# A change to a kernel

A Trainium2 kernel in Tile for eight cores. Each change is traced through the code before it is run; then its result is given, and at the end why.

## The inputs

From the reference program:

~~~python
kernel_name = 'mk_macaron_d1_jaxref_r8_36e828'
~~~

The reference program's inputs, by name, type and shape, before any split over the cores:

~~~text
L0_attn_x: bfloat16 [4, 1024, 128]
L0_attn_W_qkv: bfloat16 [128, 128]
L0_attn_W_o: bfloat16 [128, 128]
L0_ffn_ln_g: bfloat16 [128]
L0_ffn_ln_b: bfloat16 [128]
L0_ffn_router_w: bfloat16 [128, 8]
L0_ffn_eg: bfloat16 [8, 128]
L0_ffn_eb: bfloat16 [8, 128]
L0_ffn_W1: bfloat16 [8, 128, 512]
L0_ffn_b1: bfloat16 [8, 512]
L0_ffn_W2: bfloat16 [8, 128, 512]
L0_ffn_b2: bfloat16 [8, 512]
L0_ffn_Wo: bfloat16 [8, 512, 128]
L0_ffn_bo: bfloat16 [8, 128]
~~~

## The kernel

This version passes the check below.

~~~python
import concourse.bass as bass
import concourse.tile as tile
from concourse import mybir
from concourse.dve_ops import TENSOR_ADD_SAT, TENSOR_MUL_SAT
from concourse.libnrt import (
    PhysicalAddress,
    get_dma_mask_from_physical,
    logical_to_physical_core_id,
)
from concourse.kernels.custom_comms.operand import DstId, remote_transfer
A = mybir.ActivationFunctionType
OP = mybir.AluOpType
F32 = mybir.dt.float32
F32R = mybir.dt.float32r
BF = mybir.dt.bfloat16
F16 = mybir.dt.float16
EPS = 1e-5
NE = 8
G8 = [list(range(8))]
ISQ = 1.0 / 8.0**0.5
def input_shard_spec():
    return {
        "L0_attn_x": (("core_a", "core_b"), "hbm", None),
        "L0_attn_W_qkv": ("hbm", None),
    }
def send(tc, cc, sem, target, src, slot, neng, only=None):
    for arm in tc.SwitchCoreId([mybir.EngineType.Pool], n=512):
        rank = arm.logical % 8
        tgt = target(rank)
        if tgt is None:
            continue
        dst = logical_to_physical_core_id(arm.logical - rank + tgt, arm.node_id_4, trn_type="TRN2")
        pa = PhysicalAddress.from_phys(dst)
        mask = get_dma_mask_from_physical(arm.pa.phys, dst)
        engines = [e for e in range(16) if mask >> e & 1]
        engines = engines[(rank * neng) % len(engines):][:neng] if neng < len(engines) else engines
        cc.remote_dma_fused(
            [
                remote_transfer(
                    dst_ids=[DstId(rid=pa.rid, pnc=pa.pnc)],
                    dma_engine_mask=sum(1 << e for e in engines),
                    remote_sem=sem.sem,
                    src=src,
                    dst=slot(rank),
                )
            ]
        )
def kernel(tc, ins, outs):
    nc = tc.nc
    x_in, w_qkv, w_o = ins["L0_attn_x"], ins["L0_attn_W_qkv"], ins["L0_attn_W_o"]
    g_in, b_in, r_in = ins["L0_ffn_ln_g"], ins["L0_ffn_ln_b"], ins["L0_ffn_router_w"]
    eg_in, eb_in = ins["L0_ffn_eg"], ins["L0_ffn_eb"]
    w1_in, b1_in, w2_in, b2_in = ins["L0_ffn_W1"], ins["L0_ffn_b1"], ins["L0_ffn_W2"], ins["L0_ffn_b2"]
    wo_in, bo_in = ins["L0_ffn_Wo"], ins["L0_ffn_bo"]
    out = outs[0]
    with tc.sbuf_pool(name="const", bufs=1) as cp:
        def ct(shape, dt, name):
            return cp.tile(shape, dt, name=name)
        xb = ct([128, 4, 128], BF, "xb")
        nc.sync.dma_start(out=xb[:], in_=x_in[0].rearrange("(p c) d -> p c d", c=4))
        gb = ct([128, 2, 128], BF, "gb")
        nc.scalar.dma_start(out=gb[:, 0, :], in_=g_in[:].partition_broadcast(128))
        nc.scalar.dma_start(out=gb[:, 1, :], in_=b_in[:].partition_broadcast(128))
        stage = ct([88, 128], BF, "stage")
        nc.sync.dma_start(out=stage[64:72, :], in_=eg_in[:, :])
        nc.sync.dma_start(out=stage[72:80, :], in_=eb_in[:, :])
        nc.scalar.dma_start(out=stage[32:64, :], in_=b2_in.rearrange("e (c h) -> (e c) h", h=128))
        nc.sync.dma_start(out=stage[0:32, :], in_=b1_in.rearrange("e (c h) -> (e c) h", h=128))
        rt = ct([128, NE], BF, "rt")
        nc.scalar.dma_start(out=rt[:], in_=r_in[:, :])
        nc.sync.dma_start(out=stage[80:88, :], in_=bo_in[:, :])
        b1row = ct([128, NE * 4, 128], BF, "b1row")
        nc.vector.memset(b1row[:], 0.0)
        nc.scalar.dma_start(out=b1row[0:1], in_=b1_in.rearrange("(o e) (c h) -> o (e c) h", o=1, h=128))
        mhalf = ct([128, 4], F32, "mhalf")
        nc.vector.memset(mhalf[:], -0.5)
        warm = ct([128, 1], F32, "warm")
        nc.vector.memset(warm[:], 0.0)
        nc.scalar.activation(warm[:], warm[:], A.Silu)
        ident = ct([128, 128], F32, "ident")
        nc.vector.memset(ident[:], 0.0)
        nc.gpsimd.affine_select(out=ident[:], in_=ident[:], compare_op=OP.not_equal, fill=1.0, base=0, pattern=[[-1, 128]], channel_multiplier=1)
        identb = ct([128, 128], BF, "identb")
        nc.vector.tensor_copy(identb[:], ident[:])
        identh = ct([128, 128], F16, "identh")
        nc.vector.tensor_copy(identh[:], ident[:])
        identr = ct([128, 128], F32R, "identr")
        nc.vector.tensor_copy(identr[:], ident[:])
        ones = ct([128, 512], BF, "ones")
        nc.vector.memset(ones[:], 1.0)
        lim = ct([128, 2], F32, "lim")
        nc.vector.memset(lim[:, 0:1], 1e4)
        nc.vector.memset(lim[:, 1:2], -1e4)
        hmask = ct([128, 2], F32, "hmask")
        nc.vector.memset(hmask[:], 0.0)
        for k in range(4):
            nc.vector.memset(hmask[32 * k : 32 * k + 32, k % 2 : k % 2 + 1], 1.0)
        neg20 = ct([128, 1], F32, "neg20")
        nc.vector.memset(neg20[:], -20.0)
        gbf = ct([128, 2, 128], F32, "gbf")
        nc.vector.tensor_copy(gbf[:], gb[:])
        rtf = ct([128, NE], F32, "rtf")
        nc.vector.tensor_copy(rtf[:], rt[:])
        x0 = ct([128, 4, 128], F32, "x0")
        nc.vector.tensor_copy(x0[:], xb[:])
        b2c = ct([128, 32], F32, "b2c")
        b2r = ct([128, 32], F32, "b2r")
        ege = ct([128, 24], F32, "ege")
        gdram = {t: nc.dram_tensor("gates" + t, [NE, 4, 128], F32) for t in "12"}
        with tc.psum_pool(name="ps0", bufs=1) as pp:
            st = pp.tile([128, 88], BF, name="st")
            nc.tensor.transpose(st[:], stage[:], identb[0:88, 0:88])
            nc.vector.tensor_copy(ege[:], st[:, 64:88])
            nc.vector.tensor_copy(b2r[:], st[:, 32:64])
            nc.vector.tensor_scalar(b2c[:], st[:, 32:64], 20.0, None, op0=OP.add)
        def stats(wp, src, tag):
            mv = wp.tile([128, 4, 2], F32, name="mv" + tag)
            for c in range(4):
                bs = wp.tile([128, 6], F32, name=f"bs{c}")
                nc.vector.bn_stats(bs[:], src[:, c, :])
                nc.vector.bn_aggr(mv[:, c, :], bs[:])
            return mv
        def rstd(wp, mv, s1, s2, tag):
            v = wp.tile([128, 4], F32, name="v" + tag)
            nc.vector.tensor_scalar(v[:], mv[:, :, 1], s1, s2, op0=OP.mult, op1=OP.add)
            r = wp.tile([128, 4], F32, name="r" + tag)
            nc.gpsimd.tensor_tensor(r[:], v[:], mhalf[:], op=OP.pow)
            return r
        def normalize(dst, src, mv, r):
            for c in range(4):
                nc.vector.tensor_scalar(dst[:, c, :], src[:, c, :], mv[:, c, 0:1], r[:, c : c + 1], op0=OP.subtract, op1=OP.mult)
        def load_weights(lo, hi):
            for e in range(lo, hi):
                nc.gpsimd.dma_start(out=w2[:, e, :], in_=w2_in[e])
                nc.gpsimd.dma_start(out=w1[:, e, :], in_=w1_in[e])
                nc.gpsimd.dma_start(out=wo[:, e], in_=wo_in[e].rearrange("(c h) d -> h c d", h=128))
        def ffn(xsrc, acc, tag):
            with tc.sbuf_pool(name="f" + tag, bufs=1) as wp, tc.sbuf_pool(name="fw" + tag, bufs=3) as hp, tc.sbuf_pool(name="fy" + tag, bufs=4) as yp_:
                xeT = [wp.tile([128, 512], F32R, name=f"xe{e}") for e in range(NE)]
                G = wp.tile([128, NE, 512], F32, name="G")
                accT = wp.tile([128, 512], F32, name="accT")
                if tag == "1":
                    load_weights(0, 1)
                with tc.psum_pool(name="pr" + tag, bufs=1) as pp:
                    mv = stats(wp, xsrc, "a")
                    r = rstd(wp, mv, 1.0 + EPS, EPS * EPS, "a")
                    xf = wp.tile([128, 4, 128], F32, name="xf")
                    xc = wp.tile([128, 4, 128], F32, name="xc")
                    for c in range(4):
                        nc.vector.scalar_tensor_tensor(xc[:, c, :], xsrc[:, c, :], mv[:, c, 0:1], gbf[:, 0, :], op0=OP.subtract, op1=OP.mult)
                    for c in range(4):
                        nc.vector.scalar_tensor_tensor(xf[:, c, :], xc[:, c, :], r[:, c : c + 1], gbf[:, 1, :], op0=OP.mult, op1=OP.add)
                    mv2 = stats(wp, xf, "b")
                    r2 = rstd(wp, mv2, 1.0, EPS, "b")
                    if tag == "1":
                        load_weights(1, NE)
                    z = wp.tile([128, 4, 128], F32, name="z")
                    normalize(z, xf, mv2, r2)
                    zps = pp.tile([128, 512], F32, name="zps")
                    xps = pp.tile([128, 512], F32, name="xps")
                    for c in range(4):
                        nc.tensor.transpose(xps[:, c * 128 : c * 128 + 128], xf[:, c, :], ident[:])
                    for c in range(4):
                        nc.tensor.transpose(zps[:, c * 128 : c * 128 + 128], z[:, c, :], ident[:])
                    nc.vector.tensor_scalar(xeT[0][:], zps[:], ege[:, 0:1], ege[:, 8:9], op0=OP.mult, op1=OP.add)
                    xT = wp.tile([128, 4, 128], F32, name="xT")
                    nc.scalar.copy(xT[:], xps[:].rearrange("p (c t) -> p c t", c=4))
                    zT = wp.tile([128, 512], F32, name="zT")
                    nc.scalar.copy(zT[:], zps[:])
                    for e in range(1, NE):
                        nc.gpsimd.tensor_scalar(xeT[e][:], zT[:], ege[:, e : e + 1], ege[:, 8 + e : 9 + e], op0=OP.mult, op1=OP.add)
                    lps = pp.tile([128, 4, NE], F32, name="lps")
                    for c in range(4):
                        nc.tensor.matmul(lps[:, c, :], xT[:, c, :], rtf[:], start=True, stop=True)
                    lg = wp.tile([128, 4, NE], F32, name="lg")
                    nc.vector.tensor_copy(lg[:], lps[:])
                    top = wp.tile([128, 4, 8], F32, name="top")
                    for c in range(4):
                        nc.vector.max(top[:, c, :], lg[:, c, :])
                    d = wp.tile([128, 4], F32, name="d")
                    nc.vector.tensor_tensor(d[:], top[:, :, 0], top[:, :, 1], op=OP.subtract)
                    t = wp.tile([128, 4, 1], F32, name="t")
                    nc.scalar.activation(t[:, :, 0], d[:], A.Tanh, scale=0.5)
                    g2 = wp.tile([128, 4, 1], F32, name="g2")
                    nc.vector.tensor_scalar(g2[:], t[:], -0.25, 0.25, op0=OP.mult, op1=OP.add)
                    t2 = wp.tile([128, 4, 1], F32, name="t2")
                    nc.vector.tensor_scalar(t2[:], t[:], 0.5, None, op0=OP.mult)
                    a1 = wp.tile([128, 4, NE], F32, name="a1")
                    nc.vector.tensor_tensor(a1[:], lg[:], top[:, :, 1:2].to_broadcast([128, 4, NE]), op=OP.is_ge)
                    nc.vector.tensor_tensor(a1[:], a1[:], g2[:].to_broadcast([128, 4, NE]), op=OP.mult)
                    gate = wp.tile([128, NE, 4], F32, name="gate")
                    gv = gate[:].rearrange("p e c -> p c e")
                    nc.vector.tensor_tensor(gv, lg[:], top[:, :, 0:1].to_broadcast([128, 4, NE]), op=OP.is_ge)
                    nc.vector.tensor_tensor(gv, gv, t2[:].to_broadcast([128, 4, NE]), op=OP.mult)
                    nc.vector.tensor_tensor(gv, gv, a1[:], op=OP.add)
                    gT = pp.tile([32, 128], F32, name="gT")
                    nc.tensor.transpose(gT[:], gate[:].rearrange("p e c -> p (e c)"), ident[:])
                    gS = wp.tile([32, 128], F32, name="gS")
                    nc.vector.tensor_copy(gS[:], gT[:])
                    nc.sync.dma_start(out=gdram[tag].rearrange("e c p -> (e c) p"), in_=gS[:])
                    for e in range(NE):
                        nc.sync.dma_start(out=G[:, e], in_=gdram[tag][e].rearrange("c p -> (c p)").partition_broadcast(128))
                with tc.psum_pool(name="ph" + tag, bufs=3) as pp, tc.psum_pool(name="py" + tag, bufs=2) as py:
                    for e in range(NE):
                        hs = []
                        for j in range(2):
                            p2 = pp.tile([128, 2, 512], F32, name="ph")
                            p1 = pp.tile([128, 2, 512], F32, name="ph")
                            for k in range(2):
                                c = 2 * j + k
                                nc.tensor.matmul(p2[:, k, :], w2[:, e, c * 128 : c * 128 + 128], xeT[e][:], start=True, stop=True)
                            for k in range(2):
                                c = 2 * j + k
                                nc.tensor.matmul(p1[:, k, :], b1row[:, e * 4 + c, :], ones[:], start=True, stop=False)
                                nc.tensor.matmul(p1[:, k, :], w1[:, e, c * 128 : c * 128 + 128], xeT[e][:], start=False, stop=True)
                            u = hp.tile([128, 2, 512], F32, name="u")
                            s = hp.tile([128, 2, 512], F32, name="s")
                            h = hp.tile([128, 2, 512], F32R, name="h")
                            i = e * 4 + 2 * j
                            if False:
                                nc.vector.custom_op(TENSOR_ADD_SAT, out=u[:], in0=p2[:], in1=b2r[:, i : i + 2].unsqueeze(2).to_broadcast([128, 2, 512]), s0=20.0, s1=-20.0)
                                nc.scalar.activation(s[:], u[:], A.Silu)
                                nc.vector.custom_op(TENSOR_MUL_SAT, out=h[:], in0=s[:], in1=p1[:], s0=1e4, s1=-1e4)
                            else:
                                for k in range(2):
                                    nc.scalar.activation(u[:, k, :], p2[:, k, :], A.Relu, bias=b2c[:, i + k : i + k + 1])
                                nc.scalar.activation(s[:], u[:], A.Silu, bias=neg20[:])
                                v = hp.tile([128, 2, 512], F32, name="v")
                                nc.vector.scalar_tensor_tensor(v[:], s[:], 20.0, p1[:], op0=OP.min, op1=OP.mult)
                                nc.vector.tensor_scalar(h[:], v[:], 1e4, -1e4, op0=OP.min, op1=OP.max)
                            hs.append(h)
                        yp = py.tile([128, 512], F32, name="yp")
                        for c in range(4):
                            nc.tensor.matmul(yp[:], wo[:, e, c, :], hs[c // 2][:, c % 2, :], start=(c == 0), stop=(c == 3))
                        yc = yp_.tile([128, 512], F32, name="yc")
                        nc.vector.custom_op(TENSOR_ADD_SAT, out=yc[:], in0=yp[:], in1=ege[:, 16 + e : 17 + e].to_broadcast([128, 512]), s0=1e4, s1=-1e4)
                        eng = nc.vector if e == NE - 1 else nc.gpsimd
                        dst = accT if e == 0 else yc
                        eng.tensor_tensor(dst[:], yc[:], G[:, e], op=OP.mult)
                        if e:
                            eng.tensor_tensor(accT[:], accT[:], yc[:], op=OP.add)
                    xp = py.tile([128, 4, 128], F32, name="yp")
                    for c in range(4):
                        nc.tensor.transpose(xp[:, c, :], accT[:, c * 128 : c * 128 + 128], ident[:])
                    for c in range(4):
                        nc.vector.tensor_tensor(acc[:, c, :], xp[:, c, :], xsrc[:, c, :], op=OP.add)
        w1 = ct([128, NE, 512], F32R, "w1")
        w2 = ct([128, NE, 512], F32R, "w2")
        wo = ct([128, NE, 4, 128], F32R, "wo")
        every = ct([128, 8, 512], BF, "every")
        x1 = ct([128, 4, 128], F32, "x1")
        ffn(x0, x1, "1")
        wq = ct([64, 128], BF, "wq")
        nc.sync.dma_start(out=wq[:], in_=w_qkv[:, :])
        half = nc.sync.partition_id() % 2
        wot = ct([128, 2, 64], BF, "wot")
        nc.sync.dma_start(out=wot[:, 0, :], in_=w_o[:, bass.ds(half * 64, 64)])
        nc.sync.dma_start(out=wot[:, 1, :], in_=w_o[:, bass.ds(64 - half * 64, 64)])
        nc.gpsimd.memset(every[:], 0.0)
        x2 = ct([128, 4, 128], F32, "x2")
        wqT = ct([128, 64], BF, "wqT")
        wqp = ct([128, 2, 4, 32], BF, "wqp")
        wotT = ct([128, 128], BF, "wotT")
        nc.vector.memset(wqp[:], 0.0)
        with tc.psum_pool(name="psw", bufs=1) as pp:
            t1 = pp.tile([128, 64], BF, name="t1")
            nc.tensor.transpose(t1[:], wq[:], identb[0:64, 0:64])
            nc.vector.tensor_copy(wqT[:], t1[:])
            nc.vector.tensor_copy(wqp[:, :, :, 0:8].rearrange("p g k f -> p (g k) f"), wqT[:].rearrange("p (h f) -> p h f", f=8))
            t2 = pp.tile([128, 128], BF, name="t2")
            nc.tensor.transpose(t2[:], wot[:].rearrange("p a f -> p (a f)"), identb[:])
            nc.vector.tensor_copy(wotT[:], t2[:])
        with tc.sbuf_pool(name="att", bufs=1) as ap, tc.sbuf_pool(name="ep", bufs=1) as ep, tc.sbuf_pool(name="fin", bufs=2) as fp:
            mv = stats(ap, x1, "q")
            r = rstd(ap, mv, 1.0, EPS, "q")
            n1 = ap.tile([128, 4, 128], F16, name="n1")
            normalize(n1, x1, mv, r)
            nc.scalar.activation(warm[:], x1[:, 0, 0:1], A.Exp, scale=0.0)
            nT = ap.tile([128, 512], F16, name="nT")
            nTo = ap.tile([128, 512], F16, name="nTo")
            with tc.psum_pool(name="pn", bufs=1) as pp:
                nps = pp.tile([128, 512], F16, name="nps")
                for c in range(4):
                    nc.tensor.transpose(nps[:, c * 128 : c * 128 + 128], n1[:, c, :], identh[:])
                nc.vector.tensor_copy(nT[:], nps[:])
            with tc.collective(replica_groups=G8, shared_outs=[nTo[:]], sems=1, alternate_barrier_sems=True) as cc:
                send(tc, cc, cc.sems[0], lambda r: r ^ 1, nT[:], lambda r: nTo[:], 16)
                cc.wait_inc(cc.sems[0], 16, acquire=[nTo[:]])
            qT = [[ap.tile([128, 512], F16, name=f"qT{g}{hf}") for hf in range(2)] for g in range(2)]
            qz = [[ap.tile([128, 2, 512], F16, name=f"qz{g}{hf}") for hf in range(2)] for g in range(2)]
            va = [ap.tile([128, 4, 8, 32], F16, name=f"va{hf}") for hf in range(2)]
            at = ap.tile([128, 2, 4, 64], F16, name="at")
            ato = ap.tile([128, 4, 64], F16, name="ato")
            nc.gpsimd.memset(va[0][:], 1.0)
            nc.gpsimd.memset(va[1][:], 1.0)
            with tc.psum_pool(name="pS", bufs=2) as pS, tc.psum_pool(name="pT", bufs=1) as pT, tc.psum_pool(name="pO", bufs=1) as pO:
                def project_q(hf, nt, g):
                    qp = pO.tile([128, 512], F32, name="O0")
                    nc.tensor.matmul(qp[:], wqp[:, g].rearrange("p k f -> p (k f)"), nt[:], start=True, stop=True)
                    nc.vector.tensor_copy(qT[g][hf][:], qp[:])
                    if (hf, g) == (0, 0):
                        nc.scalar.activation(qz[g][hf][:, 0, :], qp[:], A.Copy, scale=hmask[:, 0:1])
                    else:
                        nc.vector.tensor_scalar(qz[g][hf][:, 0, :], qT[g][hf][:], hmask[:, 0:1], None, op0=OP.mult)
                    nc.vector.tensor_scalar(qz[g][hf][:, 1, :], qT[g][hf][:], hmask[:, 1:2], None, op0=OP.mult)
                def project_v(hf, nt):
                    vp = pO.tile([128, 4, 64], F32, name="O1")
                    for c in range(4):
                        nc.tensor.matmul(vp[:, c, :], nt[:, c * 128 : c * 128 + 128], wqT[:], start=True, stop=True)
                    nc.vector.tensor_copy(va[hf][:, :, :, 0:8], vp[:].rearrange("p c (h f) -> p c h f", f=8))
                def unit(g, E, i, lo, hi, kp):
                    hj = lo // 512
                    S = pS.tile([128, 2, 512], F32, name="S")
                    for k in range(2):
                        nc.tensor.matmul(
                            S[:, k, 0 : hi - lo],
                            qz[g][i // 4][64 * k : 64 * k + 64, kp, 128 * (i % 4) : 128 * (i % 4) + 128],
                            qT[g][hj][64 * k : 64 * k + 64, lo - 512 * hj : hi - 512 * hj],
                            start=True,
                            stop=True,
                            tile_position=(64 * k, 0),
                        )
                    nc.scalar.activation(E[i // 2][hj][:, i % 2, kp::2, lo - 512 * hj : hi - 512 * hj], S[:, :, 0 : hi - lo], A.Exp, scale=ISQ)
                def flip(E, i, hj):
                    js = [jj for jj in range(4 * hj, 4 * hj + 4) if jj > i]
                    T = pT.tile([128, 2, 16, 64], BF, name="T")
                    for b in range(4 * len(js)):
                        jj, k = js[b // 4], b % 4
                        for r in range(2):
                            nc.tensor.transpose(
                                T[:, r, b, :],
                                E[i // 2][hj][64 * r : 64 * r + 64, i % 2, k, 128 * (jj % 4) : 128 * (jj % 4) + 128],
                                identb[64 * r : 64 * r + 64, 64 * r : 64 * r + 64],
                                tile_position=(64 * r, 0),
                            )
                    for jp in sorted({jj // 2 for jj in js}):
                        sub = [jj for jj in js if jj // 2 == jp]
                        b0, nb, p0 = 4 * js.index(sub[0]), 4 * len(sub), sub[0] % 2
                        nc.vector.tensor_copy(
                            E[jp][i // 4][:, p0:2, :, 128 * (i % 4) : 128 * (i % 4) + 128].rearrange("p j k (r q) -> p (j k) r q", r=2),
                            T[:, :, b0 : b0 + nb, :].rearrange("p r b q -> p b r q"),
                        )
                def av(g, E, O, i, nh, first, last):
                    for k in range(4):
                        nc.tensor.matmul(
                            O[32 * k : 32 * k + 32, :],
                            va[i // 4][:, i % 4, 4 * g + k, :],
                            E[i // 2][nh][:, i % 2, k, :],
                            start=first,
                            stop=last,
                            tile_position=(0, 32 * k),
                            skip_group_check=True,
                        )
                def finish1(g, O):
                    Os = fp.tile([128, 512], F32, name="Os")
                    nc.vector.tensor_copy(Os[:], O[:])
                    return Os
                def finish2(g, Os, nh):
                    D = pT.tile([128, 8, 4, 32], F32, name="T")
                    for c in range(4):
                        nc.tensor.transpose(D[:, c].rearrange("p k f -> p (k f)"), Os[:, 128 * c : 128 * c + 128], ident[:])
                    rc = fp.tile([128, 4, 4, 1], F32, name="rc")
                    nc.vector.reciprocal(rc[:], D[:, 0:4, :, 8:9])
                    nc.vector.tensor_tensor(
                        at[:, nh, :, 32 * g : 32 * g + 32].rearrange("p c (k f) -> p c k f", f=8),
                        D[:, 0:4, :, 0:8],
                        rc[:].to_broadcast([128, 4, 4, 8]),
                        op=OP.mult,
                    )
                HI = range(4, 8)
                TA = [(i, 128 * i, 512) for i in range(4)]
                TB = [(i, 512, 1024) for i in range(4)]
                TC = [(i, 128 * i, 1024) for i in HI]
                Es, Os_ = {}, {}
                def tiles(g):
                    if g not in Es:
                        Es[g] = [[ep.tile([128, 2, 4, 512], BF, name=f"E{i}_{h}") for h in range(2)] for i in range(4)]
                        Os_[g] = [None, None]
                    return Es[g]
                def do_av(g, i, nh, first, last):
                    if first:
                        Os_[g][nh] = pO.tile([128, 512], F32, name=f"O{nh}")
                    av(g, Es[g], Os_[g][nh], i, nh, first, last)
                    if last:
                        Os_[g][nh] = finish1(g, Os_[g][nh])
                def do_f2(g, nh):
                    finish2(g, Os_[g][nh], nh)
                    if (g, nh) == (1, 1):
                        with tc.collective(replica_groups=G8, shared_outs=[ato[:]], sems=1, alternate_barrier_sems=True) as cc:
                            send(tc, cc, cc.sems[0], lambda r: r ^ 1, at[:, 1].rearrange("p c f -> p (c f)"), lambda r: ato[:].rearrange("p c f -> p (c f)"), 16)
                            cc.wait_inc(cc.sems[0], 16, acquire=[ato[:]])
                order = [(0, s, "A") for s in TA] + [(0, s, "B") for s in TB] + [(0, s, "C") for s in TC]
                order += [(1, s, "B") for s in TB] + [(1, s, "C") for s in TC] + [(1, s, "A") for s in TA]
                left = {(g, nh): 8 for g in range(2) for nh in range(2)}
                avq, f2q = [], []
                def push(n, g, i, nh):
                    k = left[g, nh]
                    left[g, nh] -= 1
                    avq.append((n, g, i, nh, k == 8, k == 1))
                def avstep(n, m):
                    while m and avq and avq[0][0] <= n:
                        _, g, i, nh, first, last = avq.pop(0)
                        do_av(g, i, nh, first, last)
                        if last:
                            f2q.append((n + 1, g, nh))
                        m -= 1
                def f2step(n):
                    while f2q and f2q[0][0] <= n:
                        do_f2(*f2q.pop(0)[1:])
                proj = {0: (project_v, 0, nT), 1: (project_q, 1, nTo, 0), 2: (project_v, 1, nTo), 3: (project_q, 0, nT, 1), 4: (project_q, 1, nTo, 1)}
                with tc.manual_schedule(engines={mybir.EngineType.PE}):
                    project_q(0, nT, 0)
                    flips = []
                    for n, (g, (i, lo, hi), kind) in enumerate(order):
                        E = tiles(g)
                        unit(g, E, i, lo, hi, 0)
                        avstep(n, 2)
                        unit(g, E, i, lo, hi, 1)
                        while flips:
                            flip(*flips.pop(0))
                        if n in proj:
                            proj[n][0](*proj[n][1:])
                        if hi // 128 > i + 1:
                            flips.append((E, i, lo // 512))
                        f2step(n)
                        if len(avq) > 4:
                            avstep(n, 1)
                        push(max(n + 1, 5), g, i, 0 if kind == "A" else 1)
                        if kind == "B" and i == 3:
                            for m in HI:
                                push(n + 2, g, m, 0)
                    n = len(order)
                    for f in flips:
                        flip(*f)
                    avstep(n + 9, 99)
                    f2step(n + 99)
            with tc.psum_pool(name="pz", bufs=1) as pp:
                af = ap.tile([128, 4, 128], F16, name="af")
                nc.vector.tensor_copy(af[:, :, 64:128], ato[:])
                nc.vector.tensor_copy(af[:, :, 0:64], at[:, 0])
                aps = pp.tile([128, 4, 128], F16, name="aps")
                for c in range(4):
                    nc.tensor.transpose(aps[:, c, :], af[:, c, :], identh[:])
                aT = ap.tile([128, 4, 128], F16, name="aT")
                nc.vector.tensor_copy(aT[:], aps[:])
                for c in range(4):
                    op = pp.tile([128, 128], F32, name=f"op{c}")
                    nc.tensor.matmul(op[:], aT[:, c, :], wotT[:], start=True, stop=True)
                    nc.vector.tensor_tensor(x2[:, c, :], op[:], x1[:, c, :], op=OP.add)
                nc.scalar.activation(warm[:], x2[:, 0, 0:1], A.Silu)
        res = ct([128, 4, 128], BF, "res")
        ffn(x2, res, "2")
        with tc.collective(replica_groups=G8, shared_outs=[every[:]], sems=1, alternate_barrier_sems=True) as cc:
            sem = cc.sems[0]
            for arm in tc.SwitchCoreId([mybir.EngineType.Pool], n=512):
                rank = arm.logical % 8
                dst = logical_to_physical_core_id(arm.logical - rank, arm.node_id_4, trn_type="TRN2")
                pa = PhysicalAddress.from_phys(dst)
                mask = get_dma_mask_from_physical(arm.pa.phys, dst)
                engines = [e for e in range(16) if mask >> e & 1][:8]
                cc.remote_dma_fused(
                    [
                        remote_transfer(
                            dst_ids=[DstId(rid=pa.rid, pnc=pa.pnc)],
                            dma_engine_mask=sum(1 << e for e in engines),
                            remote_sem=sem.sem,
                            src=res[:].rearrange("p c d -> p (c d)"),
                            dst=every[:, rank, :],
                        )
                    ]
                )
                if rank == 0:
                    cc.wait_inc(sem, 64, acquire=[every[:]])
        nc.sync.dma_start(out=out.rearrange("b (h p c) d -> p (b h) (c d)", h=2, p=128), in_=every[:])
~~~

## The check

Each version is built for the chip and then run in the instruction-level simulator with its race detector on. The run must end, and the outputs must be finite and agree with the reference within bounds. A version can fail by a data race, a semaphore race, a deadlock, NaN or inf, wrong values, a read of memory that it has not written, or a refusal by the build. The simulator fills memory that was never written with NaN and refuses most reads of bytes that still belong to an earlier tile. Tile gives a tile its slot at its first write; tiles of one tag take their slots in the order in which the code first writes them, while other ready work may be reordered; a deadlock over slots is found when the kernel is built. The race detector takes semaphore waits and drains, with what follows from them, as order. Queue order serves between TensorE's matmuls and transposes, except in the row-tile case below; on another engine it does not order a compute instruction's write after an earlier compute instruction's read, whatever the distance. It also counts as data races, when nothing orders them, two engines on one PSUM bank and 32-partition quadrant, reads included; two matmuls from different row tiles of one tiling mode into one bank and quadrant; and two Pool instructions in which different Q7 cores both read or both write the same 16 partitions, the cores being counted from each operand's start partition. A wait on an engine's compute instruction covers its earlier compute instructions. Most reads of SBUF or PSUM bytes last written under another tensor's name are refused, padding included.

## Change 1, to the kernel above

~~~diff
--- before.py
+++ after.py
@@ -356,14 +356,14 @@
                     nc.vector.tensor_copy(Os[:], O[:])
                     return Os
                 def finish2(g, Os, nh):
-                    D = pT.tile([128, 8, 4, 32], F32, name="T")
+                    D = pO.tile([128, 4, 4, 32], F32, name=f"O{nh}")
                     for c in range(4):
                         nc.tensor.transpose(D[:, c].rearrange("p k f -> p (k f)"), Os[:, 128 * c : 128 * c + 128], ident[:])
                     rc = fp.tile([128, 4, 4, 1], F32, name="rc")
-                    nc.vector.reciprocal(rc[:], D[:, 0:4, :, 8:9])
+                    nc.vector.reciprocal(rc[:], D[:, :, :, 8:9])
                     nc.vector.tensor_tensor(
                         at[:, nh, :, 32 * g : 32 * g + 32].rearrange("p c (k f) -> p c k f", f=8),
-                        D[:, 0:4, :, 0:8],
+                        D[:, :, :, 0:8],
                         rc[:].to_broadcast([128, 4, 4, 8]),
                         op=OP.mult,
                     )
@@ -400,6 +400,8 @@
                 def avstep(n, m):
                     while m and avq and avq[0][0] <= n:
                         _, g, i, nh, first, last = avq.pop(0)
+                        while first and any(f[2] == nh for f in f2q):
+                            do_f2(*f2q.pop(0)[1:])
                         do_av(g, i, nh, first, last)
                         if last:
                             f2q.append((n + 1, g, nh))
@@ -414,17 +416,15 @@
                     for n, (g, (i, lo, hi), kind) in enumerate(order):
                         E = tiles(g)
                         unit(g, E, i, lo, hi, 0)
+                        unit(g, E, i, lo, hi, 1)
+                        f2step(n)
                         avstep(n, 2)
-                        unit(g, E, i, lo, hi, 1)
                         while flips:
                             flip(*flips.pop(0))
                         if n in proj:
                             proj[n][0](*proj[n][1:])
                         if hi // 128 > i + 1:
                             flips.append((E, i, lo // 512))
-                        f2step(n)
-                        if len(avq) > 4:
-                            avstep(n, 1)
                         push(max(n + 1, 5), g, i, 0 if kind == "A" else 1)
                         if kind == "B" and i == 3:
                             for m in HI:
~~~

### Trace

1. The hunks in order.
   - `finish2`: `D` moves from pool `pT` tag `T` (`[128, 8, 4, 32]` F32, two banks) to pool `pO` tag `O0`/`O1` (`[128, 4, 4, 32]` F32); the two reads become `D[:, :, :, ...]`.
   - `avstep`: a `while first and any(f[2] == nh ...)` loop runs pending `do_f2` calls before a new group.
   - Main loop: both `unit` calls come first, then `f2step(n)`, `avstep(n, 2)`, flips, projections; the extra `avstep(n, 1)` for a long queue goes.

2. Shape and space. `D` is 4*4*32*4 = 2048 bytes, one bank, as large as `O` `[128, 512]` F32. `pS` holds 2*2 banks, `pT` two (2*16*64*2 = 4096 bytes), `pO` two: 8 of 8, as before. Four transposes each write 128 columns, so all columns read by DVE are written under `D`'s name. DVE takes one PSUM input in each read; `rc` is in SBUF. Legal.

3. The queue, run by hand. Pushes carry `max(n+1, 5)`, except those over `HI` with nh 0, which carry `n+2`; call the g=0 entries a0-3 (nh 0), b0-3 (nh 1), h4-7 (nh 0), c4-7 (nh 1).
   - n=5: a0,a1. n=6: a2,a3. n=7: b0,b1. n=8: b2,b3.
   - n=9: h4,h5. n=10: h6,h7, the last of (0,0), so f2q gets (11,0,0).
   - n=11: `do_f2(0,0)`, then c4,c5. n=12: c6,c7, so f2q gets (13,0,1).
   - n=13: `do_f2(0,1)`, then B0 opens (1,1). n=14, 15, 16: B1, B2, B3.
   - n=17: H4,H5. n=18: H6,H7. n=19: C4,C5. n=20: C6,C7, f2q (21,1,1).
   - n=21: `do_f2(1,1)` with its collective, then A0. n=22: A1. n=23: A2. Tail: A3, then `do_f2(1,0)`.
   All 32 entries leave, eight per (g, nh).

4. Can `D` ask for a slot that an open accumulation holds? PE order is fixed by `manual_schedule`, so that would be a deadlock. `O0` is open n=5-10 and from n=17 to the tail; its `D`s come at n=11 and after A3. `O1` is open n=7-12 and 13-20; its `D`s come at n=13, before B0, and at n=21. The while loop also keeps the invariant: an entry in f2q for nh means no later `O{nh}` has begun. Popping another nh from the head obeys the same invariant. The projections use `O0`/`O1` only up to n=4, before a0. No cycle.

5. Do slower avs block the g=1 `E` tiles, which take g=0's slots (`bufs=1`)? At n=12 `unit` writes `E0_1`; its g=0 readers are b0,b1 (n=7) and the flips at n=5,6. `E1_1` at n=14: b2,b3 at n=8 and flips at n=7,8. `E2_0`/`E3_0`, first written by the flip at n=13: h4-7 by n=10. `E2_1` at n=16: c4,c5 at n=11. `E3_1`, written by the flip at n=17: c6,c7 at n=12. `E0_0` at n=20: a0,a1 at n=5. Every old reader is earlier in PE order, although c6,c7 now follow the n=12 units.

6. Does an av read before its flip, now that avs precede flips in a trip? a3 (n=6) needs A2's flip at n=3. h4 (n=9) needs B3's flip at n=8. c7 (n=12) needs C6's flip at n=11. H4 (n=17) needs B3's flip at n=16. C7 (n=20) needs C6's flip at n=19. A1 (n=22) needs A0's flip at n=21; A2 (n=23) needs A1's at n=22; A3 follows A2's at n=23. Direct writes by `unit` are earlier still.

7. Bank conflicts and bits in the shared `O` bank. `finish1`'s DVE copy ends `O`, and `D` takes the slot only after that release; the next `O` waits for the DVE multiply. `D`'s transposes use the whole array, and `av` uses column tiles with one row tile, so no row-tile pair arises. The Trainium skill says a first matmul clears written bits over its bank and quadrants; no group is open then, and each `av` group begins with `start=first`. That closes stale accumulation.

8. Other buffers. `Os` has two slots: n=10 is used at n=11, n=12 at n=13, n=20 at n=21, the tail last. Two consecutive `unit` calls use the two `S` slots, which the exps free. The send at n=21 reads `at[:, 1]`, filled by (0,1) at n=13 and (1,1); the later (1,0) writes `at[:, 0]`, disjoint.

9. Weighing: no fault stands. The riskiest access is `D` in `O1` at n=13 between two accumulation groups; `f2step(n)` standing before `avstep(n, 2)` puts it outside both. The forecast is a pass.

Verdict before the run: it passes the check (chance of passing: 90 in 100).

### Result

The version passed the check.

## Why change 1 passed

A near version deadlocked:

~~~text
concourse.bass_interp.DeadlockException: Deadlock detected!
Tile O1_1825 (needed by I-1826, InstMatmult from kernel.py::361) is waiting for a slot of tag 'O1' (without tag= or offset=, a tile's tag is its name) of pool 'pO' (bufs=1); all of that tag's slots are held by O1_1785.
If the tiles on a line above must be live at the same time, raise bufs= for their tag or give some of them another tag.
Core 0, ins I-1827, InstMatmult from kernel.py::361 deadlocked waiting for instruction I-1826, InstMatmult from kernel.py::361 to start in instruction I-1827
[cut]
~~~

From that version to this one:

~~~diff
--- before.py
+++ after.py
@@ -401,4 +401,6 @@
                     while m and avq and avq[0][0] <= n:
                         _, g, i, nh, first, last = avq.pop(0)
+                        while first and any(f[2] == nh for f in f2q):
+                            do_f2(*f2q.pop(0)[1:])
                         do_av(g, i, nh, first, last)
                         if last:
@@ -416,4 +418,5 @@
                         unit(g, E, i, lo, hi, 0)
                         unit(g, E, i, lo, hi, 1)
+                        f2step(n)
                         avstep(n, 2)
                         while flips:
@@ -423,5 +426,4 @@
                         if hi // 128 > i + 1:
                             flips.append((E, i, lo // 512))
-                        f2step(n)
                         push(max(n + 1, 5), g, i, 0 if kind == "A" else 1)
                         if kind == "B" and i == 3:
~~~

After the change, `D` in `finish2` takes the only slot of tag `O0` or `O1`, which the accumulators in `do_av` also use. PE order is fixed by `manual_schedule`, so `D` must not be asked for while the next group of the same `nh` is open.

The tight place is trip 13. The (0,1) group ends at n=12 and queues `(13, 0, 1)`, while entry B0 of (1,1), ready at 13, opens a new `O1`. In this version `f2step(n)` stands before `avstep(n, 2)`, so `D` takes `O1`, is read and released, and only then does the new accumulator take it.

The near version called `f2step(n)` after the avs and had no `while first and any(...)` guard. B0 took `O1` first. The transposes of `finish2` then asked for a slot that could be freed only after C7's av at n=20, later in PE order. The message states this: `O1_1825`, needed by the matmult at kernel.py::361, which by the hunk header is the transpose in `finish2`, waits for tag `O1` (bufs=1) held by `O1_1785`, the (1,1) accumulator, which is the `O1` tile that the code writes last before this `D`. The deciding rule, one slot held until release, is in the message.

With `f2step` first, the guard never fires on this schedule. Whether it would suffice alone is not run.

On a chip. No chip run of this version is shown, and a pass in the simulator leaves that open.

The trace in hindsight. Steps 3 and 4 decided it: the hand-run queue puts `do_f2(0,1)` at n=13 ahead of B0, and no other `D` meets an open accumulator of its `nh`. Step 9 names the same trip and the line that protects it. The pass settles the open doubts about the `E` slots in step 5, the flip order in step 6 and the shared bank in step 7, for the simulator only. No step rested on left-out lines.

To carry over. When a temporary is moved into the single slot of an accumulator's tag under a fixed PE order, list for each trip whether the temporary is written before the next accumulator of that tag opens.
